# A change to a kernel

A Trainium2 kernel in Tile for eight cores. Each change is traced through the code before it is run; then its result is given, and at the end why.

## The inputs

From the reference program:

~~~python
kernel_name = 'mk_adj_resnorm_d4_adj_r2_918bee'
~~~

The reference program's inputs, by name, type and shape, before any split over the cores:

~~~text
x: bfloat16 [32, 256, 128]
adj: bfloat16 [32, 256, 256]
L0_gnn_W_t: bfloat16 [128, 128]
L0_gnn_b_t: bfloat16 [128]
L0_gnn_W_h: bfloat16 [128, 128]
L0_gnn_theta: bfloat16 [128, 128]
L1_gnn_eps: bfloat16 [1]
L1_gnn_W1: bfloat16 [128, 256]
L1_gnn_b1: bfloat16 [256]
L1_gnn_W2: bfloat16 [256, 128]
L1_gnn_b2: bfloat16 [128]
L2_gnn_w_se: bfloat16 [3, 128]
L2_gnn_b_se: bfloat16 [3]
L2_gnn_conv1_w: bfloat16 [128, 128, 1]
L2_gnn_bn1_g: bfloat16 [128]
L2_gnn_bn1_b: bfloat16 [128]
L2_gnn_bn1_m: bfloat16 [128]
L2_gnn_bn1_v: bfloat16 [128]
L2_gnn_conv2_w: bfloat16 [128, 128, 17]
L2_gnn_bn2_g: bfloat16 [128]
L2_gnn_bn2_b: bfloat16 [128]
L2_gnn_bn2_m: bfloat16 [128]
L2_gnn_bn2_v: bfloat16 [128]
L2_gnn_w_msg: bfloat16 [128, 128]
L2_gnn_b_msg: bfloat16 [128]
L2_gnn_w_ih: bfloat16 [384, 256]
L2_gnn_b_ih: bfloat16 [384]
L2_gnn_w_hh: bfloat16 [384, 128]
L2_gnn_b_hh: bfloat16 [384]
L3_gnn_W_q: bfloat16 [128, 128]
L3_gnn_W_k: bfloat16 [128, 128]
L3_gnn_W_v: bfloat16 [128, 128]
L3_gnn_W_e: bfloat16 [8, 1]
L3_gnn_W_o: bfloat16 [128, 128]
~~~

## The kernel

This version passes the check below.

~~~python
import ml_dtypes
import numpy as np
from concourse import bass, mybir
BF = mybir.dt.bfloat16
F32 = mybir.dt.float32
ACT = mybir.ActivationFunctionType
ALU = mybir.AluOpType
AX = mybir.AxisListType
NBAT = 4
NB = 1
NG = NBAT // NB
W = NB * 256
NBLK = NB * 2
NEG = -1.0e30
def input_shard_spec():
    c = ("core_a", "core_b", "hbm")
    return {"x": (c, None, None), "adj": (c, None, None)}
def _consts():
    bf = ml_dtypes.bfloat16
    eye = np.eye(128, dtype=np.float32)
    C = eye - 1.0 / 128
    J = np.full((128, 128), 1.0 / 128, np.float32)
    I3 = 3.0 * eye
    I2 = np.zeros((128, 2, 64), np.float32)
    for k in range(128):
        I2[k, :, k % 64] = 1.0
    pm = np.zeros((128, 2), np.float32)
    for k in range(128):
        pm[k, (k // 16) % 2] = 1.0
    big = np.concatenate([eye, C, J, I3, I2.reshape(128, 128), pm], axis=1)
    return big.astype(bf)
def kernel(tc, ins, outs):
    nc = tc.nc
    out = outs[0]
    from contextlib import ExitStack
    es = ExitStack()
    with es:
        const = es.enter_context(tc.tile_pool(name="const", bufs=1))
        wk = es.enter_context(tc.tile_pool(name="wk", bufs=4))
        ps = es.enter_context(tc.tile_pool(name="ps", bufs=8, space=bass.MemoryType.PSUM))
        def ct(shape, dt, name):
            return const.tile(shape, dt, name=name, tag=name)
        def psum(name="p", dt=F32):
            n = 512 if dt == F32 else 1024
            return ps.tile([128, n], dt, name=name, tag="p")
        mm = nc.tensor.matmul
        cst = ct([128, 642], BF, "cst")
        cdram = nc.inline_tensor(_consts(), name="cst_table")
        x_sb = ct([128, NBAT, 2, 128], BF, "x_sb")
        adj_sb = ct([128, NBAT, 512], BF, "adj_sb")
        xr = ins["x"][:, :, :].rearrange("b (p q) d -> p b q d", q=2)
        ar = ins["adj"][:, :, :].rearrange("b (p q) m -> p b (q m)", q=2)
        w_h = ct([128, 128], BF, "w_h")
        w_t = ct([128, 128], BF, "w_t")
        theta = ct([128, 128], BF, "theta")
        btc = ct([128, 1], BF, "btc")
        ld = nc.sync.dma_start
        ldA = nc.scalar.dma_start
        ld(out=adj_sb[:, 0:1], in_=ar[:, 0:1])
        ldA(out=cst[:], in_=cdram[:])
        ldA(out=x_sb[:, 0:2], in_=xr[:, 0:2])
        ld(out=w_t[:], in_=ins["L0_gnn_W_t"][:, :])
        ldA(out=theta[:], in_=ins["L0_gnn_theta"][:, :])
        ld(out=adj_sb[:, 1:2], in_=ar[:, 1:2])
        ldA(out=w_h[:], in_=ins["L0_gnn_W_h"][:, :])
        ld(out=x_sb[:, 2:4], in_=xr[:, 2:4])
        ld(out=adj_sb[:, 2:4], in_=ar[:, 2:4])
        nc.gpsimd.dma_start(out=btc[:], in_=ins["L0_gnn_b_t"][:].rearrange("(d o) -> d o", o=1))
        VR = {}
        rows = ct([32, 128], BF, "rows")
        nc.vector.memset(rows[:], 0.0)
        order = [
            ("L1_gnn_b1", 2), ("L1_gnn_b2", 1),
            ("L2_gnn_bn1_g", 1), ("L2_gnn_bn1_b", 1), ("L2_gnn_bn1_m", 1), ("L2_gnn_bn1_v", 1),
            ("L2_gnn_bn2_g", 1), ("L2_gnn_bn2_b", 1), ("L2_gnn_bn2_m", 1), ("L2_gnn_bn2_v", 1),
            ("L2_gnn_b_ih", 3), ("L2_gnn_b_hh", 3),
        ]
        r = 0
        vec_dmas = []
        for nme, k in order:
            VR[nme] = r
            vec_dmas.append((rows[r:r + k, :], ins[nme][:].rearrange("(k d) -> k d", d=128)))
            r += k
        VR["w_se"] = r
        vec_dmas.append((rows[r:r + 3, :], ins["L2_gnn_w_se"][:, :]))
        w1 = ct([128, 256], BF, "w1")
        w2 = ct([128, 2, 128], BF, "w2")
        eps_b = ct([128, 1], BF, "eps_b")
        c1w = ct([128, 128], BF, "c1w")
        c2w = ct([128, 128, 17], BF, "c2w")
        wmsg = ct([128, 128], BF, "wmsg")
        wih = ct([128, 3, 256], BF, "wih")
        whh = ct([128, 3, 128], BF, "whh")
        wq = ct([128, 128], BF, "wq")
        wkk = ct([128, 128], BF, "wkk")
        wv = ct([128, 128], BF, "wv")
        wo = ct([128, 128], BF, "wo")
        we = ct([128, 8], BF, "we")
        bmsg = ct([128, 128], BF, "bmsg")
        nc.vector.memset(bmsg[:], 0.0)
        ld(out=w1[:], in_=ins["L1_gnn_W1"][:, :])
        ld(out=w2[:], in_=ins["L1_gnn_W2"][:, :].rearrange("(k p) d -> p k d", p=128))
        ld(out=c1w[:], in_=ins["L2_gnn_conv1_w"][:, :, :].rearrange("o i k -> o (i k)"))
        ld(out=c2w[:], in_=ins["L2_gnn_conv2_w"][:, :, :])
        for i, (o_, i_) in enumerate(vec_dmas):
            ld(out=o_, in_=i_)
            if i == 2:
                ld(out=eps_b[:], in_=ins["L1_gnn_eps"][:].rearrange("(o k) -> o k", o=1).broadcast_to([128, 1]))
        ld(out=wih[:], in_=ins["L2_gnn_w_ih"][:, :].rearrange("(k p) d -> p k d", p=128))
        ld(out=whh[:], in_=ins["L2_gnn_w_hh"][:, :].rearrange("(k p) d -> p k d", p=128))
        ld(out=wmsg[:], in_=ins["L2_gnn_w_msg"][:, :])
        ld(out=wq[:], in_=ins["L3_gnn_W_q"][:, :])
        ld(out=wkk[:], in_=ins["L3_gnn_W_k"][:, :])
        ld(out=wv[:], in_=ins["L3_gnn_W_v"][:, :])
        ld(out=wo[:], in_=ins["L3_gnn_W_o"][:, :])
        ld(out=we[:], in_=ins["L3_gnn_W_e"][:, :].rearrange("h o -> o h").broadcast_to([128, 8]))
        ld(out=bmsg[0:1, :], in_=ins["L2_gnn_b_msg"][:].rearrange("(o d) -> o d", o=1))
        ident = cst[:, 0:128]
        Cc = cst[:, 128:256]
        Jm = cst[:, 256:384]
        I3 = cst[:, 384:512]
        I2 = cst[:, 512:640]
        pmb = cst[:, 640:642]
        ones = ct([128, 128], BF, "ones")
        nc.vector.memset(ones[:], 1.0)
        h1p = ct([128, NBAT, 272], BF, "h1p")
        nc.vector.memset(h1p[:, :, 0:8], 0.0)
        nc.vector.memset(h1p[:, :, 264:272], 0.0)
        BDv = ct([128, NBAT, 4, 4, 34], BF, "BDv")
        U = ct([128, NBAT * 2, 64], BF, "U")
        def fills(b):
            if b == 0:
                nc.gpsimd.memset(U[:], 0.0)
                nc.gpsimd.memset(U[:, :, 11:13], 1.0)
                nc.gpsimd.memset(U[:, :, 41:43], 1.0)
            nc.gpsimd.memset(BDv[:, b], 0.0)
            nc.gpsimd.memset(BDv[0:64, b, :, :, 16:17], 1.0)
            nc.gpsimd.memset(BDv[64:128, b, :, :, 33:34], 1.0)
        pm = ct([128, 2], F32, "pm")
        nc.vector.tensor_copy(out=pm[:], in_=pmb)
        adjT = ct([128, NBAT, 2, 256], BF, "adjT")
        mskT = ct([128, NBAT, 2, 256], BF, "mskT")
        AM = ct([128, NBAT, 2, 2, 256], BF, "AM")
        xT = ct([128, NBAT * 256], BF, "xT")
        mhalf = ct([128, NBAT * 2], F32, "mhalf")
        nc.vector.memset(mhalf[:], -0.5)
        def rsq(dst, src, eps):
            n = dst.shape[1]
            t = wk.tile([128, n], F32, name="rq", tag="rq")
            nc.vector.tensor_scalar(out=t[:], in0=src, scalar1=eps, scalar2=None, op0=ALU.add)
            nc.gpsimd.tensor_tensor(out=dst, in0=t[:], in1=mhalf[:, 0:n], op=ALU.pow)
        degn = ct([128, NBAT * 2], F32, "degn")
        normn = ct([128, NBAT * 2], F32, "normn")
        xs = ct([128, NBAT * 2, 128], BF, "xs")
        def prep(g):
            b0 = g * NB
            nc.vector.tensor_reduce(
                out=degn[:, b0 * 2:b0 * 2 + NBLK],
                in_=adj_sb[:, b0:b0 + NB].rearrange("p b (q m) -> p (b q) m", q=2),
                axis=AX.X, op=ALU.add)
            rsq(normn[:, b0 * 2:b0 * 2 + NBLK], degn[:, b0 * 2:b0 * 2 + NBLK], 1e-6)
            for b in range(b0, b0 + NB):
                tp = psum("adjt", BF)
                for qm in range(2):
                    for qn in range(2):
                        o = (qm * 2 + qn) * 128
                        nc.tensor.transpose(
                            tp[:, o:o + 128],
                            adj_sb[:, b, qn * 256:(qn + 1) * 256].rearrange("p (m q) -> p q m", q=2)[:, qm, :],
                            ident)
                nc.vector.tensor_copy(out=adjT[:, b].rearrange("p q n -> p (q n)"), in_=tp[:, 0:512])
            tp = psum("xt", BF)
            for k in range(NBLK):
                nc.tensor.transpose(tp[:, k * 128:(k + 1) * 128], x_sb[:, b0 + k // 2, k % 2, :], ident)
            nc.scalar.copy(out=xT[:, b0 * 256:b0 * 256 + W], in_=tp[:, 0:W])
        def prep_mask():
            nc.vector.tensor_scalar(
                out=mskT[:], in0=adjT[:], scalar1=0.0, scalar2=NEG, op0=ALU.is_equal, op1=ALU.mult)
            for h in range(2):
                nc.sync.dma_start(out=AM[0:64, :, :, h, :], in_=adjT[h * 64:(h + 1) * 64])
                nc.sync.dma_start(out=AM[64:128, :, :, h, :], in_=mskT[h * 64:(h + 1) * 64])
        cols = ct([128, 32], F32, "cols")
        hb = ct([128, 8], F32, "hb")
        w_hn = ct([128, 128], BF, "w_hn")
        w2c = ct([128, 2, 128], BF, "w2c")
        I1 = ct([128, 128], BF, "I1")
        b2c = ct([128, 1], F32, "b2c")
        def prep_w0():
            nc.vector.tensor_scalar(out=hb[:, 0:1], in0=btc[:], scalar1=0.5, scalar2=None, op0=ALU.mult)
            nc.vector.tensor_scalar(out=w_hn[:], in0=w_h[:], scalar1=-1.0, scalar2=None, op0=ALU.mult)
        def col(nme, k=0):
            c = VR[nme] + k
            return cols[:, c:c + 1]
        def prep_w1():
            tp = psum("vt", BF)
            nc.tensor.transpose(tp[:, 0:32], rows[:], ident[0:32, 0:32])
            nc.vector.tensor_copy(out=cols[:], in_=tp[:, 0:32])
            sm = wk.tile([128, 2], F32, name="sm", tag="sm")
            nc.vector.tensor_reduce(out=sm[:], in_=w2[:], axis=AX.X, op=ALU.add)
            nc.vector.tensor_scalar(out=sm[:], in0=sm[:], scalar1=1.0 / 128, scalar2=None, op0=ALU.mult)
            for k in range(2):
                nc.vector.tensor_scalar(out=w2c[:, k, :], in0=w2[:, k, :], scalar1=sm[:, k:k + 1], scalar2=None, op0=ALU.subtract)
            e1 = wk.tile([128, 1], F32, name="e1", tag="e1")
            nc.vector.tensor_scalar(out=e1[:], in0=eps_b[:], scalar1=1.0, scalar2=None, op0=ALU.add)
            nc.vector.tensor_scalar(out=I1[:], in0=ident, scalar1=e1[:], scalar2=None, op0=ALU.mult)
            b2b = wk.tile([128, 1], BF, name="b2b", tag="b2b")
            nc.vector.tensor_copy(out=b2b[:], in_=col("L1_gnn_b2"))
            p = psum("b2")
            mm(p[:, 0:1], Cc, b2b[:], start=True, stop=True)
            nc.vector.tensor_copy(out=b2c[:], in_=p[:, 0:1])
        bnv = ct([128, 4], F32, "bnv")
        c1s = ct([128, 128], BF, "c1s")
        c1T = ct([128, 128], BF, "c1T")
        c2T = ct([128, 17, 128], BF, "c2T")
        wmT = ct([128, 128], BF, "wmT")
        wiT = ct([128, 2, 3, 128], BF, "wiT")
        whT = ct([128, 3, 128], BF, "whT")
        seT = ct([128, 3], BF, "seT")
        gb = ct([128, 4], F32, "gb")
        def prep_w2a():
            for i in (1, 2):
                o = (i - 1) * 2
                g_, b_, m_, v_ = (col("L2_gnn_bn%d_%s" % (i, z)) for z in "gbmv")
                rs = wk.tile([128, 1], F32, name="rs", tag="rs")
                rsq(rs[:], v_, 1e-5)
                nc.vector.tensor_tensor(out=bnv[:, o:o + 1], in0=rs[:], in1=g_, op=ALU.mult)
                t = wk.tile([128, 1], F32, name="rt", tag="rt")
                nc.vector.tensor_tensor(out=t[:], in0=m_, in1=bnv[:, o:o + 1], op=ALU.mult)
                nc.vector.tensor_tensor(out=bnv[:, o + 1:o + 2], in0=b_, in1=t[:], op=ALU.subtract)
            nc.vector.tensor_scalar(out=c1s[:], in0=c1w[:], scalar1=bnv[:, 0:1], scalar2=None, op0=ALU.mult)
            nc.vector.tensor_copy(out=seT[:], in_=cols[:, VR["w_se"]:VR["w_se"] + 3])
            bi, bh = VR["L2_gnn_b_ih"], VR["L2_gnn_b_hh"]
            t = wk.tile([128, 2], F32, name="gt", tag="gt")
            nc.vector.tensor_tensor(out=t[:], in0=cols[:, bi:bi + 2], in1=cols[:, bh:bh + 2], op=ALU.add)
            nc.vector.tensor_scalar(out=gb[:, 0:2], in0=t[:], scalar1=0.5, scalar2=None, op0=ALU.mult)
            nc.vector.tensor_copy(out=gb[:, 2:3], in_=cols[:, bi + 2:bi + 3])
            nc.vector.tensor_scalar(out=gb[:, 3:4], in0=cols[:, bh + 2:bh + 3], scalar1=0.5, scalar2=None, op0=ALU.mult)
        def tr_into(srcs, dst_flat, scale=None, eng=None):
            n = len(srcs)
            for s in range(0, n, 8):
                m = min(8, n - s)
                tp = psum("wt", BF)
                for k in range(m):
                    nc.tensor.transpose(tp[:, k * 128:(k + 1) * 128], srcs[s + k], ident)
                dst = dst_flat[:, s * 128:(s + m) * 128]
                if scale is not None:
                    nc.vector.tensor_scalar(out=dst, in0=tp[:, 0:m * 128], scalar1=scale, scalar2=None, op0=ALU.mult)
                else:
                    (eng or nc.vector.tensor_copy)(out=dst, in_=tp[:, 0:m * 128])
        def prep_w2b():
            tr_into([c1w_s[:] for c1w_s in (c1s,)], c1T[:])
            tr_into([wmsg[:]], wmT[:])
            c2f = c2T[:].rearrange("i t o -> i (t o)")
            for lo in range(0, 17, 4):
                hi = min(17, lo + 4)
                tr_into([c2w[:, :, t] for t in range(lo, hi)], c2f[:, lo * 128:hi * 128])
                yield
            for c in range(2):
                tr_into([wih[:, g, c * 128:(c + 1) * 128] for g in range(3)],
                        wiT[:, c].rearrange("i g o -> i (g o)"))
                yield
            tr_into([whh[:, g, :] for g in range(2)], whT[:, 0:2].rearrange("i g o -> i (g o)"))
            tr_into([whh[:, 2, :]], whT[:, 2], scale=0.5)
            yield
        wqT = ct([128, 128], BF, "wqT")
        wkT = ct([128, 128], BF, "wkT")
        wvT = ct([128, 128], BF, "wvT")
        woT = ct([128, 128], BF, "woT")
        WB = ct([128, 4, 128], BF, "WB")
        def prep_w3():
            tr_into([wq[:]], wqT[:], scale=0.25)
            tr_into([wkk[:]], wkT[:])
            tr_into([wv[:]], wvT[:])
            p = psum("wo")
            mm(p[:, 0:128], wo[:], Cc, start=True, stop=True)
            nc.vector.tensor_copy(out=woT[:], in_=p[:, 0:128])
            nc.vector.tensor_tensor(
                out=WB[0:64].rearrange("k g (a j) -> k g a j", a=2),
                in0=I2[0:64].rearrange("k (a j) -> k a j", a=2).unsqueeze(1).broadcast_to([64, 4, 2, 64]),
                in1=we[0:64].rearrange("k (g a) -> k g a", a=2).unsqueeze(3).broadcast_to([64, 4, 2, 64]),
                op=ALU.mult)
            nc.vector.tensor_copy(out=WB[64:128], in_=I2[64:128].unsqueeze(1).broadcast_to([64, 4, 128]))
        def bslice(g):
            return range(g * NB, (g + 1) * NB)
        def lnN(c_ps, dst, nm):
            ss = wk.tile([128, NBLK], F32, name="ss" + nm, tag="ss")
            junk = wk.tile([128, 128], BF, name="jk" + nm, tag="jk")
            for k in range(NBLK):
                nc.scalar.activation(out=junk[:], in_=c_ps[:, k * 128:(k + 1) * 128], func=ACT.Square,
                                     scale=float(128 ** -0.5), accum_out=ss[:, k:k + 1])
            rs = wk.tile([128, NBLK], F32, name="rsn" + nm, tag="rsn")
            rsq(rs[:], ss[:], 1e-5)
            nc.vector.tensor_tensor(
                out=dst, in0=c_ps[:, 0:W].rearrange("p (k d) -> p k d", d=128),
                in1=rs[:].unsqueeze(2).broadcast_to([128, NBLK, 128]), op=ALU.mult)
        st = {}
        def wt(shape, dt, nm):
            return wk.tile(shape, dt, name=nm, tag=nm)
        def rowscale(rs, nm):
            dg = wt([128, NBLK, 128], BF, "dg")
            for k in range(NBLK):
                nc.vector.tensor_scalar(out=dg[:, k, :], in0=ident, scalar1=rs[:, k:k + 1], scalar2=None, op0=ALU.mult)
            rb = psum("rb")
            mm(rb[:, 0:W], ones[:], dg[:].rearrange("p k n -> p (k n)"), start=True, stop=True)
            return rb
        def L0(g):
            b0 = g * NB
            gs = slice(b0 * 256, b0 * 256 + W)
            for k in range(NBLK):
                kk = b0 * 2 + k
                nc.vector.tensor_scalar(
                    out=xs[:, kk, :], in0=x_sb[:, b0 + k // 2, k % 2, :],
                    scalar1=normn[:, kk:kk + 1], scalar2=None, op0=ALU.mult)
            nrm = wt([128, W], F32, "nrm")
            nbp = rowscale(normn[:, b0 * 2:b0 * 2 + NBLK], "n")
            nc.scalar.copy(out=nrm[:], in_=nbp[:, 0:W])
            ap_ = psum("agg")
            for i, b in enumerate(bslice(g)):
                for q in range(2):
                    mm(ap_[:, i * 256:(i + 1) * 256], xs[:, b * 2 + q, :], adjT[:, b, q, :], start=q == 0, stop=q == 1)
            hs = wt([128, W], BF, "hs")
            nc.vector.tensor_tensor(out=hs[:], in0=ap_[:, 0:W], in1=nrm[:], op=ALU.mult)
            yield
            lg = psum("lg")
            mm(lg[:, 0:W], w_t[:], xT[:, gs], start=True, stop=True)
            t = wt([128, W], BF, "t0")
            nc.scalar.activation(out=t[:], in_=lg[:, 0:W], func=ACT.Tanh, scale=0.5, bias=hb[:, 0:1])
            gt = wt([128, W], BF, "g0")
            nc.vector.tensor_scalar(out=gt[:], in0=t[:], scalar1=0.5, scalar2=0.5, op0=ALU.mult, op1=ALU.add)
            yield
            het = psum("het")
            mm(het[:, 0:W], w_h[:], xT[:, gs], start=True, stop=True)
            Q = psum("Q")
            mm(Q[:, 0:W], w_hn[:], xT[:, gs], start=True, stop=False)
            mm(Q[:, 0:W], theta[:], hs[:], start=False, stop=True)
            yield
            u = wt([128, W], BF, "u0")
            nc.vector.tensor_tensor(out=u[:], in0=Q[:, 0:W], in1=gt[:], op=ALU.mult)
            o = wt([128, W], BF, "o0")
            nc.vector.tensor_tensor(out=o[:], in0=het[:, 0:W], in1=u[:], op=ALU.add)
            rl = wt([128, W], BF, "rl")
            nc.scalar.activation(out=rl[:], in_=o[:], func=ACT.Relu, scale=-1.0)
            ex = wt([128, W], BF, "ex")
            nc.scalar.activation(out=ex[:], in_=rl[:], func=ACT.Exp, scale=-1.0)
            xo = wt([128, W], BF, "xo")
            nc.gpsimd.tensor_tensor(out=xo[:], in0=xT[:, gs], in1=o[:], op=ALU.add)
            yield
            c = psum("c0")
            for k in range(NBLK):
                s = slice(k * 128, (k + 1) * 128)
                for j, tt in enumerate((xo, rl, ex)):
                    mm(c[:, s], tt[:, s], Cc, start=j == 0, stop=j == 2)
            x1 = wt([128, NBLK, 128], BF, "x1")
            yield
            lnN(c, x1[:], "0")
            st["x1", g] = x1
            yield
        def lnT(c, x_out, bias, eps, nm):
            sq = wt([128, W], BF, "sq")
            nc.scalar.activation(out=sq[:], in_=c[:, 0:W], func=ACT.Square, bias=bias if bias is not None else 0.0)
            csb = wt([128, W], BF, "csb")
            if bias is None:
                nc.scalar.copy(out=csb[:], in_=c[:, 0:W])
            else:
                nc.scalar.activation(out=csb[:], in_=c[:, 0:W], func=ACT.Identity, bias=bias)
            yield
            vp = psum("var")
            for k in range(NBLK):
                mm(vp[:, k:k + 1], sq[:, k * 128:(k + 1) * 128], Jm[:, 0:1], start=True, stop=True)
            rs = wt([128, NBLK], F32, "rsT")
            rsq(rs[:], vp[:, 0:NBLK], eps)
            yield
            rb = rowscale(rs, nm)
            nc.vector.tensor_tensor(out=x_out, in0=rb[:, 0:W], in1=csb[:], op=ALU.mult)
        def L1(g):
            x1 = st["x1", g]
            hp = psum("h1")
            first = True
            for i, b in enumerate(bslice(g)):
                cs = slice(i * 256, (i + 1) * 256)
                mm(hp[:, cs], x1[:, i * 2, :], adjT[:, b, 0, :], start=first, stop=False, skip_group_check=True)
                first = False
                mm(hp[:, cs], x1[:, i * 2 + 1, :], adjT[:, b, 1, :], start=False, stop=False, skip_group_check=True)
                for q in range(2):
                    k = i * 2 + q
                    mm(hp[:, k * 128:(k + 1) * 128], x1[:, k, :], I1[:], start=False, stop=True, skip_group_check=True)
            hT = wt([128, W], BF, "hT")
            nc.vector.tensor_copy(out=hT[:], in_=hp[:, 0:W])
            yield
            uT = wt([128, 2, W], BF, "uT")
            for k in range(2):
                up = psum("u1")
                mm(up[:, 0:W], w1[:, k * 128:(k + 1) * 128], hT[:], start=True, stop=True)
                if k == 0:
                    nc.scalar.activation(out=uT[:, k, :], in_=up[:, 0:W], func=ACT.Relu, bias=col("L1_gnn_b1", k))
                else:
                    nc.vector.tensor_scalar(out=uT[:, k, :], in0=up[:, 0:W], scalar1=col("L1_gnn_b1", k), scalar2=0.0,
                                            op0=ALU.add, op1=ALU.max)
            yield
            c = psum("c1")
            mm(c[:, 0:W], w2c[:, 0, :], uT[:, 0, :], start=True, stop=False, skip_group_check=True)
            mm(c[:, 0:W], w2c[:, 1, :], uT[:, 1, :], start=False, stop=False, skip_group_check=True)
            for k in range(NBLK):
                mm(c[:, k * 128:(k + 1) * 128], x1[:, k, :], ident, start=False, stop=True, skip_group_check=True)
            x2 = wt([128, W], BF, "x2T")
            yield from lnT(c, x2[:], b2c[:], 1e-5, "1")
            st["x2", g] = x2
            yield
        def L2(g):
            b0 = g * NB
            x2 = st["x2", g]
            p = psum("cv1")
            mm(p[:, 0:W], c1T[:], x2[:], start=True, stop=True)
            nc.scalar.activation(
                out=h1p[:, b0:b0 + NB, 8:264].rearrange("c b (p q) -> c b q p", q=2),
                in_=p[:, 0:W].rearrange("c (b q p) -> c b q p", b=NB, q=2),
                func=ACT.Relu, bias=bnv[:, 1:2])
            k0 = b0 * 2
            sp = psum("s")
            for k in range(NBLK):
                mm(sp[:, k * 3:k * 3 + 3], x2[:, k * 128:(k + 1) * 128], seT[:], start=True, stop=True)
            yield
            S = wt([128, NBLK, 3], F32, "S")
            nc.vector.tensor_copy(out=S[:], in_=sp[:, 0:NBLK * 3].rearrange("p (k c) -> p k c", c=3))
            Ug = U[:, k0:k0 + NBLK, :]
            nc.vector.tensor_copy(
                out=Ug[:, :, 32:44].rearrange("p k (r c) -> p k r c", c=6)[:, :, :, 0:3],
                in_=S[:].unsqueeze(2).broadcast_to([128, NBLK, 2, 3]))
            nc.vector.tensor_tensor(out=Ug[:, :, 35:38], in0=S[:], in1=Ug[:, :, 32:35], op=ALU.subtract)
            nc.vector.tensor_scalar(out=Ug[:, :, 0:3], in0=Ug[:, :, 32:35], scalar1=2.0, scalar2=None, op0=ALU.mult)
            nc.vector.tensor_scalar(out=Ug[:, :, 3:9], in0=Ug[:, :, 32:38],
                                    scalar1=2.0, scalar2=None, op0=ALU.mult)
            SQ = wt([128, NBLK, 3], F32, "SQ")
            nc.vector.tensor_tensor(out=SQ[:], in0=S[:], in1=S[:], op=ALU.mult)
            qn = wt([128, NBLK], F32, "qn")
            nc.vector.tensor_reduce(out=qn[:], in_=SQ[:], axis=AX.X, op=ALU.add, negate=True)
            nc.vector.tensor_copy(out=Ug[:, :, 9:10], in_=qn[:].unsqueeze(2))
            nc.vector.tensor_tensor(out=Ug[:, :, 10:11], in0=qn[:].unsqueeze(2), in1=Ug[:, :, 9:10], op=ALU.subtract)
            nc.vector.tensor_copy(out=Ug[:, :, 43:45], in_=Ug[:, :, 9:11])
            yield
            tp = psum("ut", BF)
            for k in range(NBLK):
                nc.tensor.transpose(tp[0:64, k * 128:(k + 1) * 128], Ug[:, k, :], ident)
            LT = wt([16, W], BF, "LT")
            RT = wt([16, W], BF, "RT")
            nc.vector.tensor_copy(out=LT[:], in_=tp[0:16, 0:W])
            nc.vector.tensor_copy(out=RT[:], in_=tp[32:48, 0:W])
            yield
            A = wt([128, NB, 2, 256], BF, "A")
            for i in range(NB):
                dp = psum("dist")
                for q in range(2):
                    k = i * 2 + q
                    mm(dp[:, q * 256:(q + 1) * 256], LT[:, k * 128:(k + 1) * 128], RT[:, i * 256:(i + 1) * 256],
                       start=True, stop=True)
                nc.scalar.activation(out=A[:, i].rearrange("p q n -> p (q n)"), in_=dp[:, 0:512], func=ACT.Exp)
                nc.vector.tensor_tensor(out=A[:, i], in0=A[:, i], in1=adjT[:, b0 + i], op=ALU.mult)
            yield
            mp = psum("msg")
            for k in range(NBLK):
                s = slice(k * 128, (k + 1) * 128)
                mm(mp[:, s], x2[:, s], wmT[:], start=True, stop=False)
                mm(mp[:, s], ones[:], bmsg[:], start=False, stop=True)
            msg = wt([128, NBLK, 128], BF, "msg")
            nc.vector.tensor_scalar(out=msg[:].rearrange("p k d -> p (k d)"), in0=mp[:, 0:W], scalar1=0.0, scalar2=None, op0=ALU.max)
            yield
            p = psum("cv2")
            for t in range(17):
                mm(p[:, 0:W], c2T[:, t, :], h1p[:, b0:b0 + NB, t:t + 256], start=t == 0, stop=t == 16)
            xc0 = wt([128, W], BF, "xc0")
            if True:
                for i in range(NB):
                    cs = slice(i * 256, (i + 1) * 256)
                    nc.vector.scalar_tensor_tensor(
                        out=xc0[:, cs].rearrange("c (q p) -> c q p", q=2),
                        in0=p[:, cs].rearrange("c (p q) -> c q p", q=2),
                        scalar=bnv[:, 2:3], in1=x2[:, cs].rearrange("c (q p) -> c q p", q=2),
                        op0=ALU.mult, op1=ALU.add)
            xc = wt([128, W], BF, "xc")
            nc.vector.tensor_scalar(out=xc[:], in0=xc0[:], scalar1=bnv[:, 3:4], scalar2=0.0, op0=ALU.add, op1=ALU.max)
            yield
            np_ = psum("nmp")
            for i in range(NB):
                for q in range(2):
                    mm(np_[:, i * 256:(i + 1) * 256], msg[:, i * 2 + q, :], A[:, i, q, :], start=q == 0, stop=q == 1)
            xn = wt([128, W], BF, "xn")
            nc.vector.tensor_copy(out=xn[:], in_=np_[:, 0:W])
            def gate(gi, with_h, with_i):
                p = psum("g%d" % gi)
                terms = []
                if with_h:
                    terms.append((whT[:, gi, :], x2))
                if with_i:
                    terms += [(wiT[:, 0, gi, :], xc), (wiT[:, 1, gi, :], xn)]
                for j, (w_, x_) in enumerate(terms):
                    mm(p[:, 0:W], w_, x_[:], start=j == 0, stop=j == len(terms) - 1)
                return p
            yield
            pr = gate(0, True, True)
            tr = wt([128, W], BF, "tr")
            nc.scalar.activation(out=tr[:], in_=pr[:, 0:W], func=ACT.Tanh, scale=0.5, bias=gb[:, 0:1])
            tr1 = wt([128, W], BF, "tr1")
            nc.vector.tensor_scalar(out=tr1[:], in0=tr[:], scalar1=1.0, scalar2=None, op0=ALU.add)
            yield
            ph = gate(2, True, False)
            v = wt([128, W], F32, "vv")
            nc.vector.scalar_tensor_tensor(out=v[:], in0=ph[:, 0:W], scalar=gb[:, 3:4], in1=tr1[:], op0=ALU.add, op1=ALU.mult)
            yield
            pn = gate(2, False, True)
            w_ = wt([128, W], F32, "ww")
            nc.vector.tensor_tensor(out=w_[:], in0=pn[:, 0:W], in1=v[:], op=ALU.add)
            nn = wt([128, W], BF, "nn")
            nc.scalar.activation(out=nn[:], in_=w_[:], func=ACT.Tanh, bias=gb[:, 2:3])
            yield
            pz = gate(1, True, True)
            tz = wt([128, W], BF, "tz")
            nc.scalar.activation(out=tz[:], in_=pz[:, 0:W], func=ACT.Tanh, scale=0.5, bias=gb[:, 1:2])
            d = wt([128, W], BF, "dd")
            nc.vector.tensor_tensor(out=d[:], in0=x2[:], in1=nn[:], op=ALU.subtract)
            e = wt([128, W], BF, "ee")
            nc.vector.tensor_tensor(out=e[:], in0=tz[:], in1=d[:], op=ALU.mult)
            pp = wt([128, W], BF, "pp")
            nc.vector.tensor_tensor(out=pp[:], in0=nn[:], in1=e[:], op=ALU.add)
            yield
            c = psum("c2")
            mm(c[:, 0:W], Cc, pp[:], start=True, stop=False)
            mm(c[:, 0:W], I3, x2[:], start=False, stop=True)
            x3 = wt([128, W], BF, "x3T")
            yield from lnT(c, x3[:], None, 4e-5, "2")
            st["x3", g] = x3
            yield
        def L3(g):
            b0 = g * NB
            x3 = st["x3", g]
            qp = psum("q")
            mm(qp[:, 0:W], wqT[:], x3[:], start=True, stop=True)
            qT = wt([128, W], BF, "qT")
            nc.vector.tensor_copy(out=qT[:], in_=qp[:, 0:W])
            yield
            kp = psum("k")
            mm(kp[:, 0:W], wkT[:], x3[:], start=True, stop=True)
            BDk = wt([128, NB * 4, 2, 64], BF, "BDk")
            for a in range(2):
                nc.vector.tensor_scalar(
                    out=BDk[:, :, a, :], in0=kp[:, 0:W].rearrange("p (k j) -> p k j", j=64),
                    scalar1=pm[:, a:a + 1], scalar2=None, op0=ALU.mult)
            yield
            vp = psum("v")
            for k in range(NBLK):
                s = slice(k * 128, (k + 1) * 128)
                mm(vp[:, s], x3[:, s], wvT[:], start=True, stop=True)
            for h in range(2):
                for a in range(2):
                    nc.vector.tensor_copy(
                        out=BDv[a * 64:(a + 1) * 64, b0:b0 + NB, :, :, a * 17:a * 17 + 16]
                        .rearrange("p b (q h) g d -> p h (b q) g d", h=2)[:, h],
                        in_=vp[h * 64:(h + 1) * 64, 0:W].rearrange("p (k g a d) -> p a k g d", a=2, g=4, d=16)[:, a])
            yield
            Ob = wt([128, NBLK, 128], BF, "Ob")
            for i, b in enumerate(bslice(g)):
                op_ = psum("o")
                first = True
                pend = None
                def pv(u):
                    nonlocal first
                    PT, qj = u
                    for gx in range(4):
                        for qi in range(2):
                            for h in range(2):
                                mm(op_[:, (qi * 4 + gx) * 34:(qi * 4 + gx) * 34 + 34],
                                   PT[:, gx, h, qi * 128:(qi + 1) * 128],
                                   BDv[:, b, qj * 2 + h, gx, :],
                                   start=first, stop=(qj == 1 and h == 1), skip_group_check=True)
                                first = False
                for qj in range(2):
                    S = [psum("S%d" % gx) for gx in range(4)]
                    for gx in range(4):
                        mm(S[gx][:], WB[:, gx, :], AM[:, b, qj].rearrange("p h n -> p (h n)"),
                           start=True, stop=False, skip_group_check=True)
                    for h in range(2):
                        for gx in range(4):
                            ks = slice(gx * 32, gx * 32 + 32)
                            mm(S[gx][:, h * 256:(h + 1) * 256],
                               BDk[ks, i * 4 + qj * 2 + h].rearrange("p a j -> p (a j)"),
                               qT[ks, i * 256:(i + 1) * 256],
                               start=False, stop=True, skip_group_check=True, tile_position=(gx * 32, 0))
                    PT = wt([128, 4, 2, 256], BF, "PT")
                    for gx in range(4):
                        nc.scalar.activation(out=PT[:, gx].rearrange("p h n -> p (h n)"), in_=S[gx][:], func=ACT.Exp)
                    yield
                    if pend is not None:
                        pv(pend)
                        yield
                    pend = (PT, qj)
                yield
                pv(pend)
                yield
                ov = op_[:, 0:272].rearrange("p (a d) -> p a d", d=17)
                rc = wt([128, 16, 1], F32, "rc")
                nc.vector.reciprocal(out=rc[:], in_=ov[:, :, 16:17])
                nc.vector.tensor_tensor(
                    out=Ob[:, i * 2:(i + 1) * 2, :].rearrange("p q (h d) -> p (q h) d", d=16),
                    in0=ov[:, :, 0:16], in1=rc[:].broadcast_to([128, 16, 16]), op=ALU.mult)
            yield
            tp = psum("ot", BF)
            for k in range(NBLK):
                nc.tensor.transpose(tp[:, k * 128:(k + 1) * 128], Ob[:, k, :], ident)
            OT = wt([128, W], BF, "OT")
            nc.vector.tensor_copy(out=OT[:], in_=tp[:, 0:W])
            yield
            c = psum("c3")
            for k in range(NBLK):
                s = slice(k * 128, (k + 1) * 128)
                mm(c[:, s], OT[:, s], woT[:], start=True, stop=False)
                mm(c[:, s], x3[:, s], ident, start=False, stop=True)
            yield
            lnN(c, y_sb[:, b0 * 2:b0 * 2 + NBLK, :], "3")
            yield
        y_sb = ct([128, NBAT * 2, 128], BF, "y_sb")
        every = [ct([128, 8, NBLK * 128], BF, "every%d" % g) for g in range(NG)]
        def send(g):
            b0 = g * NB
            ksl = slice(b0 * 2, b0 * 2 + NBLK)
            with tc.collective(replica_groups=[list(range(8))], shared_outs=[every[g][:]], sems=1) as cc:
                (recv,) = cc.sems
                inc = cc.remote_dma_broadcast_einops(
                    every[g][:],
                    y_sb[:, ksl, :].rearrange("p k d -> p (k d)"), remote_sem=recv, repeat="R p f -> S p R f")
                cc.wait_inc(recv, inc, acquire=[every[g][:]])
            orr = out[:, :, :].rearrange("(r b) (p q) d -> p r b (q d)", b=NBAT, q=2)
            for b in range(b0, b0 + NB):
                nc.sync.dma_start(out=orr[:, :, b, :],
                                  in_=every[g][:, :, (b - b0) * 256:(b - b0 + 1) * 256])
        def thread(g):
            prep(g)
            yield
            if g == 0:
                prep_w0()
            yield from L0(g)
            fills(g)
            yield from L1(g)
            yield from L2(g)
            yield from L3(g)
            send(g)
        def weights():
            prep_w1()
            yield
            prep_w2a()
            yield
            prep_mask()
            yield
            yield from prep_w2b()
            prep_w3()
        ths = [thread(g) for g in range(NG)]
        wth = weights()
        SKEW = 2
        WSTART = 9
        REGION = 9
        E = mybir.EngineType
        live = list(range(NG))
        def rounds(lo, hi):
            for n in range(lo, hi):
                for g in list(live):
                    if n >= g * SKEW:
                        try:
                            next(ths[g])
                        except StopIteration:
                            live.remove(g)
                if n >= WSTART:
                    next(wth, None)
        with tc.manual_schedule(engines={E.PE, E.DVE, E.Activation, E.Pool}):
            rounds(0, 6)
            next(wth)
            rounds(6, REGION)
        rounds(REGION, 200)
~~~

## The check

Each version is built for the chip and then run in the instruction-level simulator with its race detector on. The run must end, and the outputs must be finite and agree with the reference within bounds. A version can fail by a data race, a semaphore race, a deadlock, NaN or inf, wrong values, a read of memory that it has not written, or a refusal by the build. The simulator fills memory that was never written with NaN and refuses most reads of bytes that still belong to an earlier tile. Tile gives a tile its slot at its first write; tiles of one tag take their slots in the order in which the code first writes them, while other ready work may be reordered; a deadlock over slots is found when the kernel is built.

## Change 1, to the kernel above

~~~diff
--- before.py
+++ after.py
@@ -149,16 +149,10 @@
             t = wk.tile([128, n], F32, name="rq", tag="rq")
             nc.vector.tensor_scalar(out=t[:], in0=src, scalar1=eps, scalar2=None, op0=ALU.add)
             nc.gpsimd.tensor_tensor(out=dst, in0=t[:], in1=mhalf[:, 0:n], op=ALU.pow)
-        degn = ct([128, NBAT * 2], F32, "degn")
         normn = ct([128, NBAT * 2], F32, "normn")
         xs = ct([128, NBAT * 2, 128], BF, "xs")
         def prep(g):
             b0 = g * NB
-            nc.vector.tensor_reduce(
-                out=degn[:, b0 * 2:b0 * 2 + NBLK],
-                in_=adj_sb[:, b0:b0 + NB].rearrange("p b (q m) -> p (b q) m", q=2),
-                axis=AX.X, op=ALU.add)
-            rsq(normn[:, b0 * 2:b0 * 2 + NBLK], degn[:, b0 * 2:b0 * 2 + NBLK], 1e-6)
             for b in range(b0, b0 + NB):
                 tp = psum("adjt", BF)
                 for qm in range(2):
@@ -173,6 +167,14 @@
             for k in range(NBLK):
                 nc.tensor.transpose(tp[:, k * 128:(k + 1) * 128], x_sb[:, b0 + k // 2, k % 2, :], ident)
             nc.scalar.copy(out=xT[:, b0 * 256:b0 * 256 + W], in_=tp[:, 0:W])
+            yield
+            dp = psum("deg")
+            for k in range(NBLK):
+                for q in range(2):
+                    mm(dp[:, k:k + 1], adjT[:, b0 + k // 2, q, (k % 2) * 128:(k % 2 + 1) * 128], ones[:, 0:1],
+                       start=q == 0, stop=q == 1)
+            rsq(normn[:, b0 * 2:b0 * 2 + NBLK], dp[:, 0:NBLK], 1e-6)
+            yield
         def prep_mask():
             nc.vector.tensor_scalar(
                 out=mskT[:], in0=adjT[:], scalar1=0.0, scalar2=NEG, op0=ALU.is_equal, op1=ALU.mult)
@@ -632,8 +634,7 @@
                 nc.sync.dma_start(out=orr[:, :, b, :],
                                   in_=every[g][:, :, (b - b0) * 256:(b - b0 + 1) * 256])
         def thread(g):
-            prep(g)
-            yield
+            yield from prep(g)
             if g == 0:
                 prep_w0()
             yield from L0(g)
@@ -653,23 +654,22 @@
             prep_w3()
         ths = [thread(g) for g in range(NG)]
         wth = weights()
-        SKEW = 2
-        WSTART = 9
+        E = mybir.EngineType
+        JOINT = 17
+        LAG = 7
+        WSTART = 8
+        ev = []
+        for g in range(NG):
+            for k in range(120):
+                ev.append((k + (0 if k < JOINT else LAG * (g // 2)), g))
+        for k in range(20):
+            ev.append((WSTART + k, 9))
+        ev.sort()
+        def run(lo, hi):
+            for t, g in ev:
+                if lo <= t < hi:
+                    next(wth if g == 9 else ths[g], None)
         REGION = 9
-        E = mybir.EngineType
-        live = list(range(NG))
-        def rounds(lo, hi):
-            for n in range(lo, hi):
-                for g in list(live):
-                    if n >= g * SKEW:
-                        try:
-                            next(ths[g])
-                        except StopIteration:
-                            live.remove(g)
-                if n >= WSTART:
-                    next(wth, None)
         with tc.manual_schedule(engines={E.PE, E.DVE, E.Activation, E.Pool}):
-            rounds(0, 6)
-            next(wth)
-            rounds(6, REGION)
-        rounds(REGION, 200)
+            run(0, REGION)
+        run(REGION, 1000)
~~~

### Trace

1. The diff, in order.
 - The `degn` tile goes, and so does the `tensor_reduce` on `adj_sb` with its early `rsq`.
 - `prep` gains a `yield`, then a PSUM tile `dp` (tag "p"), four one-column matmuls over `adjT` and `ones`, `rsq` from `dp` into `normn`, and a second `yield`.
 - `thread` replaces `prep(g)` and one `yield` with `yield from prep(g)`.
 - The driver: `rounds` with `SKEW = 2`, `WSTART = 9` and an explicit `next(wth)` after round 5 becomes a sorted event list with no initial skew, `JOINT = 17`, `LAG = 7` and `WSTART = 8`.

2. Degree matmul, values. For k=0 the stationary operand is `adjT[:, b, q, 0:128]`: partitions are the columns m of half q, and the free axis is the rows n of half 0. The product with `ones[:, 0:1]` is a [128,1] row sum over 128 values of m, and q=0 then q=1 covers all 256. For k=1 the free slice is 128:256, the rows of half 1. `normn` column `b0*2+k` is used with `x_sb[:, b0 + k // 2, k % 2, :]`, the same half. The indices agree.

3. Degree matmul, PSUM bits. Does the `start` on column 1 spoil column 0? The Trainium skill's PSUM page says a first matmul clears the bits of the whole 2 KiB bank on the written quadrants, but not the data. Column 0 has already had q=0 and q=1 by then, and column 1 accumulates only onto itself. Nothing is lost.

4. Operands of the new code. `dp` is read by `nc.vector.tensor_scalar` in `rsq`, which writes the SBUF tile `t`. The `nc.gpsimd.tensor_tensor` takes `t` and `mhalf`, both in SBUF, so GpSimd never touches PSUM. `ones` is filled by `nc.vector.memset(ones[:], 1.0)` before any thread starts. `adjT` for batch b is copied in the previous step of the same thread. `normn` is written at step k=1 and first read by `L0` at step k=2. These accesses are in order.

5. Steps of one thread, counted by `next` calls.
 - k=0: transposes and `xT`, first yield of `prep`.
 - k=1: degree and `rsq`, second yield.
 - k=2: `prep_w0` for g=0, then `L0` to the yield after `hs`.
 - k=3: `gt`. k=4: `het` and `Q`. k=5: up to `xo`. k=6: `c0` and the `x1` tile. k=7: `lnN` and `st["x1", g]`.
 - k=8: `fills(g)`, then `L1` up to the yield after `hT`.
 Every k below 17 is placed at time k for all four threads, since the lag term is 0 there.

6. Steps of the weights. Events are `(WSTART + k, 9)`: time 8 runs `prep_w1`, time 9 `prep_w2a`, time 10 `prep_mask`, times 11 to 18 the eight yields of `prep_w2b`, and time 19 `prep_w3`. The 20 events suffice. Within one time the sort is by the second field, so at time 8 the order is (8,0), (8,1), (8,2), (8,3), (8,9).

7. Which weight tiles does the k=8 step of a thread read? `L1` opens with
 `mm(hp[:, k * 128:(k + 1) * 128], x1[:, k, :], I1[:], start=False, stop=True, ...)`.
 The only writer of `I1` is in `prep_w1`: `nc.vector.tensor_scalar(out=I1[:], in0=ident, scalar1=e1[:], ...)`. By step 6, `prep_w1` is emitted at (8,9), after all four threads have emitted their `L1` opening. So two `I1` matmuls for each of four batches, eight in all, stand in the code before the first write of `I1`.

8. Does another line put `prep_w1` earlier? In the passing driver the explicit `next(wth)` after `rounds(0, 6)` emitted it before round 6. Thread 0, with one yield after `prep`, reached `L1` at its step 7, in round 7, so the write came ahead of it. The diff deletes that call. The new region `run(0, REGION)` covers times 0 to 8 in the sorted order, and (8,9) is its last entry. No earlier call of `wth` exists.

9. Could the scheduler reverse the two? Dependencies are drawn from the order in which accesses are traced. A read traced first has no producer; the later write becomes a write after that read and is held behind it. The region is also under `manual_schedule` with PE and DVE, the reader's and the writer's engines, both listed. `I1` is a `const` tile with its own tag and gets its slot at its first write, which comes after the reads. The bytes read are therefore unwritten on every schedule.

10. Other weight tiles, same test.
 - `cols` for `L1_gnn_b1` is read at k=9, after time 8.
 - `w2c` and `b2c` are read at k=10.
 - `L2` starts at k=13: `c1T` comes from time 11, `bnv` from time 9 and `seT` from time 9.
 - `wmT` is read at k=17 and written at 11. `c2T` is read at k=18 and finished by 15.
 - `gate` runs from k=20 on, with `wiT` done by 17 and `whT` by 18.
 - `wqT` belongs to `prep_w3` at 19, ahead of `L3`.
 Only `I1` is reversed; `hb` and `w_hn` from `prep_w0` are emitted by thread 0 before every reader.

11. PSUM slots in the paired `L3`. Threads 0 and 1 each write four `S` banks and one `op_`. The four `S` tiles of a thread are freed by exps emitted in the same step, before the next thread asks for four. No circular wait over the eight slots shows in that order.

12. Weighing. The degree rewrite holds in values, operands and bits. The schedule change moves the first use of `I1` ahead of its only write, by position inside time 8, and no line restores the order. The forecast is a read of memory never written, met at the first `L1` matmul with `I1`. NaN from that memory, or a refusal at build over a tile with no slot, would be other faces of the same fault and rank behind it.

Verdict before the run: it reads memory that it has not written, or goes out of bounds (chance of passing: 3 in 100).

### Result

The version read memory that it had not written, or went out of bounds.

~~~text
concourse.bass_interp.WorkerFailure: Worker process crashed during simulation: 1 (exit code 1), 2 (exit code 1), 3 (exit code 1), 4 (exit code 1), 5 (exit code 1), 6 (exit code 1), 7 (exit code 1), 8 (exit code 1)
Worker 1 raised RuntimeError: Attempt to read data for sbuf tensor I1_185 (id: 44) accessed memory that's uninitialized
(The other workers' errors are in this exception's `raised`, and on stderr.)
~~~

## Trying a fix

Step 7 found it: `I1_185` in worker 1's error is the tile `I1`, which the `L1` matmuls at time 8 read before `prep_w1` writes it at (8,9). The repair must place `prep_w1` in an earlier time; `WSTART` alone decides that.

~~~diff
--- before.py
+++ after.py
@@ -658,5 +658,5 @@
         JOINT = 17
         LAG = 7
-        WSTART = 8
+        WSTART = 7
         ev = []
         for g in range(NG):
~~~

With `WSTART = 7`, `prep_w1` stands at (7,9), after the four `lnN` steps and before (8,0). Every later weight step moves one time earlier, which only widens its lead over its readers; `prep_w3` lands at 18. `prep_w2a` now falls inside the manual region, where its inputs are already traced. The remaining risk is slots: four `c0` banks are released before the weights ask for two, and four threads share four-buffer work tags. That looks closed. Chance of passing: 88 in 100.

The patched version passed the check.

The pass confirms that writing `I1` at (7,9), one time before the `L1` steps, cures the fault; the patched version was not run on a chip. "`WSTART` alone decides that" is false: a separate `next(wth)` before time 8, like the one the diff deleted, would also place the write. Nor must the repair use an earlier time: it is enough that `prep_w1` comes before (8,0), so a weights entry that sorts first within time 8 would also order the write before the reads (not run). The whole change is kept; what is given up is the scheduler's freedom over `prep_w2a`, now inside the manual region.

## Why change 1 failed

The deciding rule is that dependencies follow traced order: a read traced before the only write has no producer, and the write waits behind it. Before the change, the separate `next(wth)` between `rounds(0, 6)` and `rounds(6, REGION)` protected these lines. A chip would be harmed too (not run): PE would use whatever bytes SBUF holds in place of (1+eps)·identity and add the product to `hp`.

The trace in hindsight. The forecast was right, by the real cause; steps 6 to 9 decided it and hold. One wording in step 7 is off: `L1` opens with two `adjT` matmuls, and the two `I1` matmuls follow them in the same step; its count and its order against the write stand. The result settles the doubt left in step 12: the build accepted the kernel, and the simulator refused the read before any NaN was reported. The patched version keeps the degree matmuls and the paired `L3`, so its pass agrees with steps 2 to 4 and 11 in simulation.

To carry over. When a change reorders hand-interleaved generators, recount the step at which each constant tile is written and at which it is first read, including the tie order within one time of a sorted event list.
